# A change to a kernel

A Trainium2 kernel in raw Bass. Each change is traced through the code before it is run; then its result is given, and at the end why.

## The inputs

The reference program's inputs, by name, type and shape:

~~~text
x: float32 [6250, 256]
src: int32 [200000]
dst: int32 [200000]
edge_weight: float32 [200000]
L0_gnn_W1: float32 [256, 256]
L0_gnn_W2: float32 [256, 256]
L0_mix_wq: float32 [256, 256]
L0_mix_wk: float32 [256, 256]
L0_mix_wv: float32 [256, 256]
L0_mix_wo: float32 [256, 256]
L0_mix_bo: float32 [256]
L0_mix_ln_k_g: float32 [64]
L0_mix_ln_k_b: float32 [64]
L0_mix_ln_v_g: float32 [64]
L0_mix_ln_v_b: float32 [64]
L0_ffn_gate_w: float32 [256, 16]
L0_ffn_gate_b: float32 [16]
L0_ffn_w1: float32 [16, 256, 512]
L0_ffn_b1: float32 [16, 512]
L0_ffn_w2: float32 [16, 512, 256]
L0_ffn_b2: float32 [16, 256]
L0_ffn_gamma: float32 [256]
L0_ffn_beta: float32 [256]
~~~

## The kernel

This version passes the check below. Parts that the changes do not touch are left out, as marked.

~~~python
from contextlib import ExitStack
import concourse.bass as bass
from concourse import mybir
F32 = mybir.dt.float32
I32 = mybir.dt.int32
ALU = mybir.AluOpType
ACT = mybir.ActivationFunctionType
AX = mybir.AxisListType
P = 128
N = 6250
D = 256
E = 200000
T = -(-N // P)
NP = T * P
HD = 64
H2 = 2 * D // HD
X = 16
FF = 512
ST = (2 * NP) // P + X - 1
NO_SLOT = 1 << 20
RW = D + 4
NONE = 2 * NP
EPS = 1e-5
REG = NP + P
CT = 7
NC = T // CT
assert NC * CT == T and T % 2 == 1 and ST % 2 == 1
QT = 4
QK = 6
Q = P // QT
UG = QT * QK
GU = 34
HK = 3
HB = 3
STEPS = GU * QK
NU = 25
KB = 30
# ... lines 38 to 44 stand in the diff
C0 = GU * UG
DC = NU * KB
NCH = C0 + DC + 2
EP = NCH * P
CG = 1
DG = NCH // 2
RING = 4
SLOTS = RING * QT
BLD = 3
CREDIT = 24
AHEAD = 4
FAR = 1.0e6
FG = 8
FR = NCH // FG
FSTEPS = 2 * (FR * T + 1)
MMP = 112
MMC = NCH // MMP
# ... lines 62 to 68 stand in the diff
        self.eng, self.sem, self.at, self.n = eng, sem, 0, 0
    def link(self, ins):
        ins.then_inc(self.sem, 1)
        self.n += 1
        self.eng.wait_ge(self.sem, self.at + self.n)
    def post(self, ins):
        ins.then_inc(self.sem, 1)
        self.n += 1
    def until(self, back):
        self.eng.wait_ge(self.sem, self.at + (self.n - back))
    def turn(self, i, per):
        self.at = self.base + i * per
        self.n = 0
    def enter(self):
        self.base = self.at + self.n
    def leave(self, turns, per):
        assert self.n == per, self.n
        self.at, self.n = self.base + turns * per, 0
def in_pairs(eng, half, tile):
    for b in range(2):
        tile(b, b, 0, False)
    with eng.Fori(1, half) as j:
        for b in range(2):
            tile(j * 2 + b, b, j, False)
    tile(half * 2, 0, half, True)
def in_turns(eng, n, slots, tile):
    for b in range(slots):
        tile(b, b, 0)
    with eng.Fori(1, n // slots) as j:
        for b in range(slots):
            tile(j * slots + b, b, j)
    for i in range(n // slots * slots, n):
        tile(i, i % slots, i // slots)
def wait_from(eng, sem, value):
    if not isinstance(value, int) or value > 0:
        eng.wait_ge(sem, value)
def cols(a, start, n):
    return a[:, start:start + n] if isinstance(start, int) else a[:, bass.ds(start, n)]
def gps_layer(nc, x, src_t, dst_t, dst_g, wt_t, w1t, gw2, wq, wkv_t, wo_t, bo, kv_g, kv_b,
              gate_w, gate_b, w1, b1_t, w2, b2, gamma, beta, out):
    with ExitStack() as ctx:
# ... lines 110 to 116 left out
        bank = [sums[:, 0:512], sums[:, 512:1024]]
        bank += [ctx.enter_context(nc.psum_tensor(f"bank{n}", [P, 512], F32))[:] for n in range(2, 8)]
        bld, app, plg, pld = [bank[2], bank[3], bank[5]], bank[4], bank[6], bank[7]
        kvt, kvm, kvs = bank[2], bank[3], bank[5]
# ... lines 121 to 131 left out
        build = sb("build", [P, LR * P + MR * WT + WT])
# ... lines 133 to 165 left out
        mva = sb("mva", [P, T, 2])
        sda = sb("sda", [P, T])
        rsa = sb("rsa", [P, T])
        nba = sb("nba", [P, T])
        dkg = sb("dkg", [P, GU * QT])
        dkr = sb("dkr", [P, GU * QT])
        dk0 = sb("dk0", [P, GU + NU])
        reg = sb("reg", [P, 6])
        slab = pa[:, 0:T * P]
        slab3 = slab.rearrange("p (s q) -> p s q", q=P)
        gath = [pa[:, T * P + k * D:T * P + (k + 1) * D] for k in range(SLOTS)]
        lohot = [build[:, k * P:(k + 1) * P] for k in range(LR)]
        mvs = [build[:, LR * P + k * WT:LR * P + (k + 1) * WT] for k in range(MR)]
        iotaw = build[:, LR * P + MR * WT:]
        SCRATCH = NCH + 4 * DC
        tab = t1s[:, NCH + DC:NCH + 3 * DC]
        lo, nkey = tab[:, 0:DC], tab[:, DC:2 * DC]
        off = t1s[:, NCH + 3 * DC:SCRATCH].bitcast(I32)
        dgr = build[0:MMP, 0:MMC * P].bitcast(I32).rearrange("p (c e) -> p c e", e=P)
        w1t_s = build[:, 2560:3072].rearrange("p (a n) -> p a n", a=2)
        gw2_s = build[:, 3072:3584].rearrange("p (a n) -> p a n", a=2)
        dsti = t1s[:, 0:NCH].bitcast(I32)
        srcd = t1s[:, NCH:NCH + DC].bitcast(I32)
        g0 = T * P
        ext = pa[:, g0:g0 + 2 * NCH].bitcast(I32).rearrange("p (c m) -> p c m", m=2)
        bp = build[:, 3600:3600 + DC]
        src_i = build[:, 4400:4400 + DC].bitcast(I32)
        exc = build[:, 0:DC]
        dtmp = build[:, 850:850 + NU]
        gmx = build[:, 900:900 + GU * QT]
        gwd = build[:, 1050:1050 + GU * QT]
        umx = build[:, 1190:1190 + GU]
        run_row = build[:, 1230:1231]
        gmn = pa[0:1, g0 + 3200:g0 + 3200 + 2 * FR].bitcast(I32).rearrange("o (m g) -> o m g", m=2)
        cnt = build[0:1, 1250:1251 + FR]
        one_row = build[0:1, 1650:1651 + FR]
# ... lines 202 to 215 stand in the diff
        bo_s, bet, gam = (after[:, 1024 + k * D:1024 + (k + 1) * D] for k in range(3))
        gw = after[:, 1792:1824].rearrange("p (a n) -> p a n", a=2)
        gb = after[:, 1824:1840]
        XR = 4
        YR = 2 * CT
        xin = [pa[:, b * D:(b + 1) * D] for b in range(XR)]
        xnr = [pa[:, 1024 + b * D:1024 + (b + 1) * D] for b in range(XR)]
        xT4 = [pa[:, 2048 + b * 512:2560 + b * 512] for b in range(2)]
        x1s = [pa[:, 3072 + b * D:3072 + (b + 1) * D] for b in range(XR)]
        yT = [pa[:, 4096 + b * D:4096 + (b + 1) * D].rearrange("p (a q) -> p a q", a=2) for b in range(2)]
        yk = pa[:, 6664:6664 + YR * RW].rearrange("p (q w) -> p q w", w=RW)
        y3 = t1s[:, 0:T * RW].rearrange("p (q w) -> p q w", w=RW)
        blank = build[:, 1024:1284]
        def batch(k, n=1):
            a = build[:, 1284 + k * CT * X:1284 + (k + n) * CT * X]
            return a.rearrange("p (k q e) -> p k q e", k=n, e=X) if n > 1 else a.rearrange("p (q e) -> p q e", e=X)
        lgs = batch(0, 2)
        ne = batch(2)
        ohx = batch(3, 2)
        mask = batch(5)
        msq = batch(6)
        rank = batch(7)
        prod = batch(8, 2)
        tix = build[:, 2404:2404 + CT]
        mrow = build[:, 2418:2418 + X]
        posf = build[:, 2434:2434 + 2 * CT].rearrange("p (q k) -> p q k", k=2)
        iota_x = iota_n[:, 0:X]
        eoff = build[:, 2448:2464]
        fr = [build[:, 2464 + 4 * b:2468 + 4 * b] for b in range(XR)]
        fmv = [build[:, 2480 + 2 * b:2482 + 2 * b] for b in range(XR)]
        st6 = build[:, 2488:2494]
        pidx = [sb(f"pidx{b}", [P, CT, 2], I32) for b in range(2)]
        mxa = sb("mxa", [P, T, 2])
        pw = [sb(f"pw{k}", [P, T]) for k in range(2)]
        we1 = [pa[:, b * 2048:b * 2048 + 1024].rearrange("p (a f) -> p a f", a=2) for b in range(2)]
        we2 = [pa[:, b * 2048 + 1024:b * 2048 + 2048].rearrange("p (a f) -> p a f", a=4) for b in range(2)]
# ... lines 252 to 288 left out
        s_m_ld = [sem(f"s_m_ld{b}") for b in range(2)]; s_m_tp = sem("s_m_tp"); s_m_xT = sem("s_m_xT")
        s_m_mm = sem("s_m_mm"); s_m_sq = sem("s_m_sq"); s_m_var = sem("s_m_var"); s_m_sd = sem("s_m_sd")
        s_m_r = sem("s_m_r"); s_m_kvn = sem("s_m_kvn"); s_m_acc = sem("s_m_acc"); s_wkv = sem("s_wkv")
# ... lines 292 to 302 left out
        s_f_ld = [sem(f"s_f_ld{b}") for b in range(FS)]; s_f_xb = sem("s_f_xb"); s_f_ln = sem("s_f_ln")
        s_f_var = sem("s_f_var"); s_f_r = sem("s_f_r"); s_f_sd = sem("s_f_sd")
        s_f_out = sem("s_f_out"); s_f_st = [sem(f"s_f_st{b}") for b in range(FS)]
        def tile_of(step, shift):
            return nc.s_assert_within(step + shift, 0, T - 1,
                                      skip_runtime_bounds_check_because="it is a tile number")
        def first_row(eng):
            return (eng.value_load(flo[0:1, 0:1], min_val=0, max_val=FR),
                    eng.value_load(flo[0:1, 1:2], min_val=1, max_val=FR + 1))
        def row_of(first, j):
            return nc.s_assert_within(first + j, 0, FR, skip_runtime_bounds_check_because="the rows end with the last")
        def row_steps(eng, r):
            return (eng.value_load(cols(fst, r, 1), min_val=0, max_val=FSTEPS),
                    eng.value_load(cols(fst, r + 1, 1), min_val=1, max_val=FSTEPS))
        def total(eng):
            return eng.value_load(fst[0:1, FR + 1:FR + 2], min_val=1, max_val=FSTEPS)
        def window_of(eng, q):
            return eng.value_load(t0_i[0:1, q:q + 1], min_val=0, max_val=T - 2)
        SLOT1 = (("m", 7), ("m", 14), ("m", 21), ("m", 29), ("p", 1), ("p", 3), ("p", 4), ("p", 6), ("p", 2))
        SLOT2 = (("p", 0), ("p", 1), ("p", 2), ("p", 3), ("p", 4), ("p", 5), ("p", 6), ("p", 3), ("p", 6))
        def steps_at(i, where, n, layer):
            if layer:
                first, after = STEPS * max(i - 1, 0) // (NU - 1), STEPS * i // (NU - 1)
            else:
                first, after = STEPS * i // NU, STEPS * (i + 1) // NU
            assert after - first <= len(SLOT1)
            slots = sorted((SLOT2 if layer else SLOT1)[:after - first])
            return [first + k for k, slot in enumerate(slots) if slot == (where, n)]
        made, halves_at = HB, {}
        for i in range(NU):
            for p in range(CT):
                before = STEPS * i // NU + sum(len(steps_at(i, "m", m, 0)) for m in range(KB))
                before += sum(len(steps_at(i, "p", q, 0)) for q in range(p))
                if made < STEPS // HK and HK * (made - HB) + HK <= before:
                    halves_at[i, p] = made
                    made += 1
# ... lines 339 to 346 stand in the diff
            return slab[:, p * CT * P:(p + 1) * CT * P]
        early = [(srcs[:], src_t[:, 0:C0]), (srcd, src_t[:, C0:C0 + DC]), (dsti, dst_t[:, 0:NCH]), (wts[:], wt_t[:, 0:C0]),
                 (tabs[0][:, 2, :], wt_t[:, C0:C0 + KB]), (tabs[1][:, 2, :], wt_t[:, C0 + KB:C0 + 2 * KB]),
                 (w1t_s, w1t.rearrange("(a p) n -> p a n", p=P)), (gw2_s, gw2.rearrange("(a p) n -> p a n", p=P))]
        late = [(wkv, wkv_t.rearrange("(a p) n -> p a n", p=P)), (kvg, kv_g.partition_broadcast(P)),
                (kvb, kv_b.partition_broadcast(P)), (wq_s, wq.rearrange("(a p) n -> p a n", p=P)),
                (wo_s, wo_t.rearrange("(a p) n -> p a n", p=P)), (bo_s, bo.partition_broadcast(P)),
                (bet, beta.partition_broadcast(P)), (gam, gamma.partition_broadcast(P)),
                (gw, gate_w.rearrange("(a p) n -> p a n", p=P)), (gb, gate_b.partition_broadcast(P))]
        def tails(eng, half):
            for e in range(half, X, 2):
                end = eng.value_load(ends[0:1, e:e + 1], min_val=e * REG, max_val=e * REG + NP)
                eng.dma_start(ys_d[bass.ds(end, P), :], blank).then_inc(s_zs, 16)
        def half_of(eng):
            return eng.value_load(pairs[0:1, 0:1], min_val=NP // P - 1, max_val=ST // 2 - 1) + 1
        def expert(eng, i):
            return eng.value_load(cols(eid, i, 1), min_val=0, max_val=X)
        def new_expert(eng, e, ready, load):
            eng.nop(nofuse=True)
            with eng.If(e < X):
                load(nc.s_assert_within(e, 0, X - 1, skip_runtime_bounds_check_because="just compared"))
            with eng.Else():
                eng.sem_inc(ready, 32)
        def w1_load(eng, e, b):
            def load(e):
                eng.dma_start(we1[b], w1[bass.ds(e, 1), :, :].rearrange("o (a p) f -> p (o a) f", p=P)
                              ).then_inc(s_e_w1[b], 16)
                eng.dma_start(be1[b], b1_t[bass.ds(e, 1), :, :].rearrange("o p a -> p (o a)")
                              ).then_inc(s_e_w1[b], 16)
            new_expert(eng, e, s_e_w1[b], load)
        def w2_load(eng, e, b):
            def load(e):
                eng.dma_start(we2[b], w2[bass.ds(e, 1), :, :].rearrange("o (a p) f -> p (o a) f", p=P)
                              ).then_inc(s_e_w2[b], 16)
                eng.dma_start(be2[b], b2[bass.ds(e, 1), :].rearrange("o d -> (o d)").partition_broadcast(P)
                              ).then_inc(s_e_w2[b], 16)
# ... lines 383 to 385 left out
        def _(sp):
            sp.dma_start(dgr, dst_g.rearrange("g c e -> (g c) e").rearrange("(p c) e -> p c e", p=MMP)).then_inc(s_sch_ld, 16)
            def block_rows(t, c):
                return t[c * (CT * P):(c + 1) * (CT * P), :].rearrange("(q p) d -> p q d", p=P)
            def block_sb(t, c):
                return t[:, c * (CT * D):(c + 1) * (CT * D)].rearrange("p (q d) -> p q d", d=D)
            for c in range(NC):
                sp.dma_start(block_sb(t0s, c), block_rows(x, c)).then_inc(s_x[c], 16)
            sp.wait_ge(s_sch, 1)
            sp.dma_start(sched_d.rearrange("(p c) m -> p c m", c=MMC), mnmx[:]).then_inc(s_sch_st, 16)
            sp.wait_ge(s_sch_st, 16)
            sp.dma_start(ext, sched_d.rearrange("c m -> (c m)").partition_broadcast(P)
                         .rearrange("p (c m) -> p c m", m=2)).then_inc(s_sch_ld, 16)
            for c in range(NC):
                sp.wait_ge(s_xn, c + 1)
                sp.dma_start(block_rows(xn_d, c), block_sb(t0s, c)).then_inc(s_xst, 16)
            sp.wait_ge(s_tab, 1)
            sp.dma_start(tab_d, tab).then_inc(s_tst, 16)
            sp.dma_start(off_d, off[0:1, :]).then_inc(s_tst, 16)
            sp.wait_ge(s_tst, 32)
            def turn_tables(i):
                b = i % TABS
                sp.wait_ge(s_lo, (i - TABS) * KB + KB)
                sp.wait_ge(s_mv, (i - TABS) * KB + KB)
                c = i * KB
                sp.dma_start(tabs[b][:, 0:2, :], tab_d.rearrange("p (k c) -> p k c", k=2)[:, :, c:c + KB]).then_inc(s_tl[b], 16)
                sp.dma_start(tabs[b][:, 2, :], wt_t[:, C0 + c:C0 + c + KB]).then_inc(s_tl[b], 16)
                sp.dma_start(offs[b][:], off_d[:, c:c + KB]).then_inc(s_tl[b], 16)
            for i in range(NU):
                sp.wait_ge(s_bev, i * KB + KB + BLD)
                if i + TABS < NU:
                    turn_tables(i + TABS)
                for p in range(CT):
                    sp.dma_start(rows(slab_d, i)[:, p * CT * P:(p + 1) * CT * P], plane(p)).then_inc(s_slab[p], 16)
            def xn_load(u, b):
                sp.dma_start(xno[b], rows(xn_d, u)).then_inc(s_m_ld[b], 16)
            def slab_load(i, p):
                sp.dma_start(plane(p), rows(slab_d, i)[:, p * CT * P:(p + 1) * CT * P]).then_inc(s_slab[p], 16)
            sp.wait_ge(s_bmm, NU * KB + CREDIT)
# ... lines 425 to 430 stand in the diff
                slab_load(0, p)
            sp.wait_ge(s_acc, 1)
            for c in range(NC):
                sp.dma_start(block_rows(h1_d, c), block_sb(t1s, c)).then_inc(s_h1, 16)
            for i in range(NU):
                for p in range(CT):
# ... lines 437 to 448 stand in the diff
                if u >= XR:
                    sp.wait_ge(s_d_tp, u - XR + 1)
                sp.dma_start(xnr[b], rows(xn_d, u)).then_inc(s_d_in[b], 16)
                if u >= XR:
                    sp.wait_ge(s_d_x1, u - XR + 1)
                sp.dma_start(xin[b], rows(x, u)).then_inc(s_d_in[b], 16)
            for u in range(T):
                x_load(u)
            sp.wait_ge(s_blank, 2)
            sp.dma_start(ys_d[X * REG:X * REG + (X - 1) * P, :].rearrange("(p r) w -> p r w", p=P),
                         blank.unsqueeze(1).broadcast_to([P, X - 1, RW])).then_inc(s_zs, 16)
            sp.wait_ge(s_ends, 1)
            tails(sp, 0)
            sp.wait_ge(s_eid, 1)
            sp.wait_ge(s_kept, T)
            half = half_of(sp)
            for b in range(2):
                w1_load(sp, expert(sp, b), b)
            sp.wait_ge(s_r_all, 1)
            sp.wait_ge(s_zs, 16 * (1 + X))
            def slot_row(i):
                return sp.value_load(cols(erow, i, 1), min_val=0, max_val=X * REG + (X - 2) * P)
            def y_load(row, b):
                sp.dma_start(ys[b], ys_d[bass.ds(row, P), :]).then_inc(s_e_x[b], 16)
            for b in range(2):
                y_load(slot_row(b), b)
            def e_turn(i, b, n, last):
                e = expert(sp, i + 2)
                row = slot_row(i + 2)
                sp.wait_ge(s_e_yT, i + 1)
                y_load(row, b)
                sp.wait_ge(s_e_h, i + 1)
                sp.wait_ge(s_e_hT, i + 1)
                w1_load(sp, e, b)
            in_pairs(sp, half - 1, e_turn)
            sp.wait_ge(s_e_st[0], half * 16 + 16)
            sp.wait_ge(s_e_st[1], half * 16)
            sp.nop(nofuse=True)
# ... lines 487 to 495 left out
        def _(pool):
# ... lines 497 to 528 left out
            def all_rows(layer, table):
# ... lines 530 to 532 left out
                with pool.Fori(0, n_rows) as j:
# ... lines 534 to 536 left out
                    pool.nop(nofuse=True)
# ... lines 538 to 541 left out
                    pool.nop(nofuse=True)
# ... lines 543 to 547 left out
                pool.nop(nofuse=True)
# ... lines 549 to 574 left out
            def e_scatter(i, b, n, last):
                pool.wait_ge(s_e_ev, i + 1)
                pool.nop(nofuse=True)
# ... lines 578 to 581 left out
            def c_tile(i, b, n):
# ... lines 583 to 586 left out
                pool.nop(nofuse=True)
# ... lines 588 to 590 left out
        def _(act):
# ... lines 592 to 600 left out
            act.activation(dstf[:], dsti[:, 0:C0], ACT.Copy).then_inc(s_dst, 1)
# ... lines 602 to 609 left out
                c = i * KB + m
                a = mvs[c % MR]
                if m == 0 and i >= TABS:
                    act.wait_ge(s_tl[i % TABS], 48 * (i // TABS))
                act.wait_ge(s_bmm, c - MR + 1 + CREDIT)
                k = chunk_at(m)
                act.activation(a, iotaw, ACT.Abs, bias=tabs[i % TABS][:, 1, k:k + 1]).then_inc(s_mt, 1)
                act.wait_ge(s_mt, c + 1)
                act.activation(a, a, ACT.Relu, bias=ones[:, 0:1], scale=-1.0).then_inc(s_mv, 1)
            def blanks(i, p):
                act.wait_ge(s_ap, i * CT + p + 1)
                act.wait_ge(s_slab[p], i * 16 + 16)
                act.activation(plane(p), zero[:].broadcast_to([P, CT * P]), ACT.Copy).then_inc(s_z, 1)
            def takes(steps, layer):
                for s in steps:
                    if s % QK == QK - 1:
                        u = s // QK
                        g = GU * layer + u
                        act.wait_ge(s_hu, STEPS * layer + s + 1)
                        wait_from(act, s_plg, g)
                        act.nop(nofuse=True)
                        act.activation(ob[0][:], bank[u % 2][:, 0:D], ACT.Copy).then_inc(s_obg, 1)
            def take_dense(i, layer):
                d = NU * layer + i
                act.wait_ge(s_ap, d * CT + CT)
                wait_from(act, s_pld, d)
                act.nop(nofuse=True)
                act.activation(ob[1][:], app[:, 0:D], ACT.Copy).then_inc(s_obd, 1)
            act.wait_ge(s_pool, 9)
            act.wait_ge(s_tab, 1)
            for m in range(EARLY_MV):
                moving(0, m)
            for i in range(NU):
                for m in range(KB):
                    if m + EARLY_MV < KB:
                        moving(i, m + EARLY_MV)
# ... lines 646 to 681 stand in the diff
                act.wait_ge(s_d_tp, u + 1)
                if u >= 2:
                    act.wait_ge(s_d_mm, u - 1)
                act.activation(xT4[u % 2], bank[u % 2], ACT.Copy).then_inc(s_d_oT, 1)
            def root(u):
                act.wait_ge(s_d_var, u + 1)
                f = fr[u % XR]
                act.activation(f[:, 1:2], f[:, 0:1], ACT.Sqrt).then_inc(s_d_sd, 1)
            def norm_y(u):
                act.wait_ge(s_d_rs, u + 1)
                if u >= YR:
                    act.wait_ge(s_sc[u % YR], 32 * (u // YR))
                f = fr[u % XR]
                for to in (y3[:, u, 0:D], yk[:, u % YR, 0:D]):
                    ins = act.activation(to, x1s[u % XR], ACT.Identity, bias=f[:, 3:4], scale=f[:, 2:3])
                ins.then_inc(s_d_y, 1)
            def y_turned(u):
                act.wait_ge(s_d_yt, u + 1)
                if u >= 2:
                    act.wait_ge(s_d_lg, u - 1)
                act.activation(yT[u % 2], bank[4][:, 0:D].rearrange("p (a q) -> p a q", a=2), ACT.Copy
                               ).then_inc(s_d_yT, 1)
            act.wait_ge(s_acc2, 1)
            for v in range(T + 3):
                if 0 <= v - 2 < T:
                    root(v - 2)
                if v - 3 >= 0:
                    y_turned(v - 3)
                if v < T:
                    x_turned(v)
                if 0 <= v - 2 < T:
                    norm_y(v - 2)
            act.wait_ge(s_ends, 1)
            tails(act, 1)
            act.wait_ge(s_pd, 1)
            act.activation(pw[1][:], pw[1][:], ACT.Exp).then_inc(s_exp, 1)
# ... lines 718 to 730 left out
            def e_turned(i, b):
                act.wait_ge(s_e_tp, i + 1)
                act.activation(cols(places, i, 1), ys[b][:, D:D + 1], ACT.Copy)
                act.activation(eyT[b], bank[b][:, 0:D].rearrange("p (a q) -> p a q", a=2), ACT.Copy
# ... lines 735 to 760 left out
        def _(pe):
            def transpose(ps, row_tile, signal=None):
                for a in range(2):
                    ins = pe.transpose(ps[:, a * P:(a + 1) * P], row_tile[:, a * P:(a + 1) * P], ident[:])
                if signal is not None:
                    ins.then_inc(signal, 1)
# ... lines 767 to 812 left out
            def place_dense(i, layer):
                d = NU * layer + i
                pe.wait_ge(s_obd, d + 1)
                pe.wait_ge(s_hpd, 2 * d + 2)
                wait_from(pe, s_pad, d)
                for h in range(2):
                    ins = pe.matmul(pld[:, h * D:(h + 1) * D], hotp[1][h][:], ob[1][:], start=True, stop=True)
                ins.then_inc(s_pld, 1)
            def all_gathered(steps, layer):
                for s in steps:
                    gathered(s, layer)
                    if s % QK == 1 and s > QK:
                        place_gathered(s // QK - 1, layer)
            def all_rows(layer):
                first, n_rows = first_row(pe)
                steps = total(pe)
                with pe.Fori(0, n_rows) as j:
                    r = row_of(first, j)
                    before, after = row_steps(pe, r)
                    pe.wait_ge(s_fg, (n_rows + j + 1 if layer else j + 1) * (16 * FG))
                    pe.nop(nofuse=True)
                    with pe.Fori(before, after) as step:
                        pe.wait_ge(s_fo, step + steps + 1 if layer else step + 1)
                        for k in range(FG):
                            ins = pe.matmul(bank[0][:, 0:D], hot[k], gath[k], start=k == 0, stop=k == FG - 1)
                        ins.then_inc(s_fm, 1)
            for i in range(NU):
                for m in range(KB):
                    build_chunk(i * KB + m)
                    if m == 2 and i > 0:
                        place_dense(i - 1, 0)
                    all_gathered(steps_at(i, "m", m, 0), 0)
                for p in range(CT):
                    apply(i, p, t0s, 0)
                    all_gathered(steps_at(i, "p", p, 0), 0)
            place_gathered(GU - 1, 0)
# ... lines 849 to 869 stand in the diff
            def mix_in():
                pe.wait_ge(s_wc, 1)
                for p in range(2):
                    ins = pe.matmul(kvm[:, p * D:(p + 1) * D], kvT[:, p, :], wo_s[:, p, :], start=True, stop=True)
                ins.then_inc(s_w, 1)
            def mix_out():
                pe.wait_ge(s_wc, 2)
                for i in range(2):
                    for p in range(2):
                        ins = pe.matmul(kvt[:, i * D:(i + 1) * D], wq_s[:, p, i * P:(i + 1) * P], t1[:, p, :],
# ... lines 880 to 907 stand in the diff
            pe.wait_ge(s_wc, 3)
            pe.wait_ge(s_acc2, 1)
            def turn_in(u):
                b = u % XR
                pe.wait_ge(s_d_in[b], 32 * (u // XR + 1))
                if u >= 2:
                    pe.wait_ge(s_d_oT, u - 1)
                transpose(bank[u % 2], t0s[:, u * D:(u + 1) * D])
                transpose(bank[u % 2][:, D:2 * D], xnr[b], s_d_tp)
            def x1_mm(u):
                pe.wait_ge(s_d_oT, u + 1)
                if u >= 2:
                    pe.wait_ge(s_d_x1, u - 1)
                xt = xT4[u % 2].rearrange("p (a q) -> p a q", a=4)
                to = bank[2 + u % 2][:, 0:D]
                for a in range(2):
                    pe.matmul(to, xt[:, a, :], w12[:, a, :], start=a == 0, stop=False)
                for a in range(2):
                    ins = pe.matmul(to, xt[:, 2 + a, :], mixm[:, a, :], start=False, stop=a == 1)
                ins.then_inc(s_d_mm, 1)
            def turn_y(u):
                pe.wait_ge(s_d_y, u + 1)
                if u >= 1:
                    pe.wait_ge(s_d_yT, u)
                transpose(bank[4], y3[:, u, :], s_d_yt)
            def gate_mm(u):
                pe.wait_ge(s_d_yT, u + 1)
                q = u % CT
                if u >= 2 * CT and q == 0:
                    pe.wait_ge(s_r_mask, u // CT - 1)
                for a in range(2):
                    ins = pe.matmul(bank[5 + u // CT % 2][:, q * X:(q + 1) * X], yT[u % 2][:, a, :], gw[:, a, :],
                                    start=a == 0, stop=a == 1)
                ins.then_inc(s_d_lg, 1)
            def rank_mm(c):
                pe.wait_ge(s_r_mask, c + 1)
# ... lines 944 to 995 left out
        def _(dve):
# ... lines 997 to 1006 left out
            link(dve.tensor_reduce(mnmx[:, :, 0], dgr, AX.X, ALU.min))
            dve.tensor_reduce(mnmx[:, :, 1], dgr, AX.X, ALU.max).then_inc(s_sch, 1)
# ... lines 1009 to 1041 left out
            link(dve.tensor_reduce(dkg[:], by_run(ext[:, 0:C0, 0]), AX.X, ALU.min))
            link(dve.tensor_reduce(gmx, by_run(ext[:, 0:C0, 1]), AX.X, ALU.max))
            link(dve.tensor_reduce(dk0[:, 0:GU], by_row(dkg[:]), AX.X, ALU.min))
            link(dve.tensor_reduce(umx, by_row(gmx), AX.X, ALU.max))
            link(dve.tensor_reduce(dkd, lows, AX.X, ALU.min))
            link(dve.tensor_tensor(gwd, gmx, dkg[:], ALU.subtract))
            link(dve.tensor_tensor(umx, umx, dk0[:, 0:GU], ALU.subtract))
            link(dve.tensor_reduce(reg[:, 0:1], gwd, AX.X, ALU.max))
            link(dve.tensor_reduce(reg[:, 2:3], umx, AX.X, ALU.max))
# ... lines 1051 to 1055 left out
            link(dve.tensor_reduce(reg[:, 1:2], exc, AX.X, ALU.max))
# ... lines 1057 to 1059 left out
            link(dve.tensor_reduce(reg[:, 4:5], apart, AX.XY, ALU.min))
# ... lines 1061 to 1099 left out
            link(dve.tensor_reduce(gmn[:, 0, :], ext_rows[:, :, :, 0], AX.X, ALU.min))
            link(dve.tensor_reduce(gmn[:, 1, :], ext_rows[:, :, :, 1], AX.X, ALU.max))
# ... lines 1102 to 1125 left out
            def offsets(i):
                if i >= TABS:
                    dve.wait_ge(s_tl[i % TABS], 48 * (i // TABS))
                return nc.values_load_multi_w_load_instructions(
                    offs[i % TABS][0:1, :], engines=[mybir.EngineType.DVE], min_val=0, max_val=P - W,
                    skip_runtime_bounds_check_because="it is bounded by the subtraction from the span's end")[1]
# ... lines 1132 to 1164 left out
            def place_add(k, q, table):
# ... lines 1166 to 1169 left out
                dve.nop(nofuse=True)
# ... lines 1171 to 1175 left out
            def dense_hots(i, layer):
                place_hots(1, GU + i, NU * layer + i, s_pld, s_hpd)
# ... lines 1178 to 1214 left out
                lo_hot(0, m)
            dve.wait_ge(s_t1z, 2)
            at = offsets(0)
            for i in range(NU):
                for m in range(KB):
                    add_chunk(i, m, at)
                    if m + EARLY_LO < KB:
                        lo_hot(i, m + EARLY_LO)
                    all_gathered(steps_at(i, "m", m, 0), 0, t1s)
                if i < NU - 1:
                    at = None
                    at = offsets(i + 1)
                for p in range(CT):
                    if p == 0 and i > 0:
                        place_add(1, GU + i - 1, t1s)
                    if (i, p) in halves_at:
                        half_hots(halves_at[i, p])
                    all_gathered(steps_at(i, "p", p, 0), 0, t1s)
                    if i < NU - 1:
                        for m in range(p * 4, min(EARLY_LO, (p + 1) * 4)):
                            lo_hot(i + 1, m)
                    if p == 3:
                        dense_hots(i, 0)
            dve.wait_ge(s_wl, 16 * len(late))
            wv = wkv.rearrange("p a (h c) -> p (a h) c", c=HD)
            link(dve.tensor_reduce(hsum, wv, AX.X, ALU.add))
            link(dve.tensor_scalar(hsum, hsum, 1.0 / HD, None, ALU.mult))
            dve.tensor_tensor(wv, wv, hsum.unsqueeze(2).broadcast_to([P, 2 * H2, HD]), ALU.subtract
                              ).then_inc(s_wkv, 1)
            place_add(0, GU - 1, t1s)
            place_add(1, GU + NU - 1, t1s)
            all_rows(0, t1s)
            mark(s_acc)
            for k in range(2):
                half_hots(STEPS // HK + k)
            dve.wait_ge(s_ap, CT * NU)
# ... lines 1251 to 1257 stand in the diff
            def kv_norm(u):
# ... lines 1259 to 1273 stand in the diff
                for h in range(4):
                    p, o = h // 2, (h % 2) * HD
                    link(dve.tensor_scalar(kvT[o:o + HD, p, o:o + HD], kvs[o:o + HD, p * P + o:p * P + o + HD],
                                           1.0 / N, None, ALU.mult))
                mark(s_wc)
            def mix_mid():
                dve.wait_ge(s_w, 2)
                link(dve.tensor_copy(t1.rearrange("p a n -> p (a n)"), kvm))
                mark(s_wc)
            def mix_out():
                dve.wait_ge(s_w, 3)
# ... lines 1285 to 1307 stand in the diff
            place_add(1, GU + NU - 1, t0s)
            all_rows(1, t0s)
            dve.wait_ge(s_ap, 2 * CT * NU)
            link(dve.memset(y3[:, :, D:RW], 0.0))
            link(dve.tensor_copy(y3[:, :, D], tok[:]))
            link(dve.memset(yk[:, :, D:RW], 0.0))
            mark(s_acc2)
            dve.memset(blank[:, 0:D], 0.0).then_inc(s_blank, 1)
            dve.memset(blank[:, D:RW], float(NONE)).then_inc(s_blank, 1)
            link(dve.tensor_scalar(eoff, iota_x, float(REG), None, ALU.mult))
            link(dve.memset(mrow, 0.0))
            def x1_rows(u):
                b = u % XR
                dve.wait_ge(s_d_mm, u + 1)
                dve.wait_ge(s_d_in[b], 32 * (u // XR + 1))
                if u >= XR:
                    dve.wait_ge(s_d_y, u - XR + 1)
                    dve.wait_ge(s_kept, u - XR + 1)
                link(dve.tensor_tensor(x1s[b], bank[2 + u % 2][:, 0:D], xin[b], ALU.add))
                dve.tensor_tensor(x1s[b], x1s[b], bo_s, ALU.add).then_inc(s_d_x1, 1)
                dve.wait_ge(s_d_x1, u + 1)
                link(dve.bn_stats(st6, x1s[b]))
                link(dve.bn_aggr(fmv[b], st6))
                dve.tensor_scalar(fr[b][:, 0:1], fmv[b][:, 1:2], EPS, None, ALU.add).then_inc(s_d_var, 1)
            def scale_y(u):
                f = fr[u % XR]
                dve.wait_ge(s_d_sd, u + 1)
                link(dve.reciprocal(f[:, 2:3], f[:, 1:2]))
                dve.scalar_tensor_tensor(out=f[:, 3:4], in0=fmv[u % XR][:, 0:1], scalar=-1.0, in1=f[:, 2:3],
                                         op0=ALU.mult, op1=ALU.mult).then_inc(s_d_rs, 1)
            def over_tiles(a):
                return a.unsqueeze(1).broadcast_to([P, CT, X])
            def over_experts(a):
                return a.unsqueeze(2).broadcast_to([P, CT, X])
            def choose(c):
                dve.wait_ge(s_d_lg, CT * (c + 1))
# ... lines 1344 to 1347 left out
                for k in range(2):
                    link(dve.tensor_reduce(tmx[:, :, k], lgs[:, k], AX.X, ALU.max))
# ... lines 1350 to 1352 left out
                    link(dve.tensor_reduce(tix, ne, AX.X, ALU.min))
# ... lines 1354 to 1362 left out
            def places_of(c):
# ... lines 1364 to 1371 left out
                for k in range(2):
                    link(dve.tensor_tensor(prod[:, k], ohx[:, k], rank, ALU.mult))
                    link(dve.tensor_reduce(posf[:, :, k], prod[:, k], AX.X, ALU.add))
# ... lines 1375 to 1394 left out
            link(dve.tensor_reduce(tcol[:, 0:1], ne1, AX.X, ALU.add))
            link(dve.tensor_tensor(ne1, ne1, nt_f[:, 0, :], ALU.mult))
            link(dve.tensor_reduce(tcol[:, 1:2], ne1, AX.X, ALU.add))
# ... lines 1398 to 1425 left out
            def c_tile(i, b, n):
# ... lines 1427 to 1445 left out
                if first:
                    own.until(0)
                    link(dve.bn_stats(st6, c[0]))
                    dve.nop(nofuse=True)
# ... lines 1450 to 1504 left out
~~~

## The check

Each version is built for the chip and then run in the instruction-level simulator with its race detector on. The run must end, and the outputs must be finite and agree with the reference within bounds. A version can fail by a data race, a semaphore race, a deadlock, NaN or inf, wrong values, a read of memory that it has not written, or a refusal by the build. The simulator fills memory that was never written with NaN and refuses most reads of bytes that still belong to an earlier tile.

## Change 1, to the kernel above

~~~diff
--- before.py
+++ after.py
@@ -38,7 +38,7 @@
 LR = 24
 MR = 18
 EARLY_LO = 24
-EARLY_MV = 14
+EARLY_MV = 18
 TABS = 2
 W = 7
 WT = W * T
@@ -62,7 +62,7 @@
 assert EP >= E and 2 * DG == NCH and MMP * MMC == NCH and FR * FG == NCH
 KV = 2
 KVT = (T - 1) // KV
-assert KV * KVT + 1 == T and KVT < NU
+assert KV * KVT + 1 == T and KVT == NU - 1
 assert KB % 2 == 0 and EARLY_LO <= LR and EARLY_MV <= MR and QK % HK == 0 and FG * P <= HB * HK * P
 class Links:
     def __init__(self, eng, sem):
@@ -202,14 +202,14 @@
         cum = build[0:1, 2050:2051 + FR]
         wkv = build[:, 0:1024].rearrange("p (a n) -> p a n", a=2)
         kvg, kvb = build[:, 1024:1536], build[:, 1536:2048]
-        sq, kvn = build[:, 2048:2560], build[:, 2560:3072]
+        kvn = [build[:, 2048 + b * 512:2560 + b * 512] for b in range(2)]
         xno = [build[:, 3072 + b * D:3072 + (b + 1) * D] for b in range(2)]
-        xT = build[:, 3584:3840].rearrange("p (a q) -> p a q", a=2)
+        xT = [build[:, 5896 + b * D:6152 + b * D].rearrange("p (a q) -> p a q", a=2) for b in range(2)]
         after = build[:, 4024:5896]
         r8 = after[:, 1840:1856].rearrange("p (m h) -> p m h", m=2)
         hsum = after[:, 1856:1872]
-        t1 = sq.rearrange("p (a n) -> p a n", a=2)
-        kvT = kvn[:, 0:D].rearrange("p (a n) -> p a n", a=2)
+        t1 = kvn[1].rearrange("p (a n) -> p a n", a=2)
+        kvT = kvn[0][:, 0:D].rearrange("p (a n) -> p a n", a=2)
         mixm = build[:, 0:512].rearrange("p (a n) -> p a n", a=2)
         wq_s = after[:, 0:512].rearrange("p (a n) -> p a n", a=2)
         wo_s = after[:, 512:1024].rearrange("p (a n) -> p a n", a=2)
@@ -339,8 +339,23 @@
         assert made == STEPS // HK
         def chunk_at(m):
             return m // 2 + m % 2 * (KB // 2)
-        def kv_of(i):
-            return KV if i < KVT else 1 if i == KVT else 0
+        PROJ0 = {1: 0, 3: 1, 5: 2}
+        def proj_at(i, p):
+            if i == 0:
+                return PROJ0.get(p)
+            return {1: 2 * i + 1, 4: 2 * i + 2}.get(p) if i < KVT else None
+        def turn_at(i, p):
+            if i == 0 and p < 5:
+                return {0: 0, 1: 1, 3: 2}.get(p)
+            return {5: proj_at(i + 1, 1), 1: proj_at(i, 4)}.get(p)
+        def norm_at(i, p):
+            return proj_at(i, p - 1) if i == 0 else proj_at(i, p - 2)
+        def sum_at(i, p):
+            if i == 0:
+                return {4: 0, 6: 1}.get(p)
+            if i == 1 and p == 0:
+                return 2
+            return {6: proj_at(i, 1), 2: proj_at(i - 1, 4) if i > 1 else None}.get(p)
         def rows(t, i):
             return t[i * P:(i + 1) * P, :] if isinstance(i, int) else t[bass.ds(i * P, P), :]
         def plane(p):
@@ -425,6 +440,7 @@
             for to, given in late:
                 sp.dma_start(to, given).then_inc(s_wl, 16)
             xn_load(0, 0)
+            xn_load(1, 1)
             for p in range(CT):
                 sp.wait_ge(s_slab[p], 16 * NU)
                 sp.wait_ge(s_ap, CT * (NU - 1) + p + 1)
@@ -437,12 +453,10 @@
                     sp.wait_ge(s_ap, i * CT + CT * NU + p + 1)
                     if i < NU - 1:
                         slab_load(i + 1, p)
-                    if kv_of(i) == KV:
-                        if p == 0:
-                            xn_load(i * KV + 1, 1)
-                        if p == 3:
-                            sp.wait_ge(s_m_tp, i * KV + 1)
-                            xn_load(i * KV + 2, 0)
+                    u = turn_at(i, p)
+                    if u is not None and u + 2 < T:
+                        sp.wait_ge(s_m_tp, u + 1)
+                        xn_load(u + 2, u % 2)
             sp.wait_ge(s_acc2, 1)
             def x_load(u):
                 b = u % XR
@@ -646,36 +660,33 @@
                     takes(steps_at(i, "m", m, 0), 0)
                 for p in range(CT):
                     if i < NU - 1:
-                        for m in range(p * 2, min(EARLY_MV, (p + 1) * 2)):
+                        for m in range(8 + 2 * (p - 1) if p else 0, min(EARLY_MV, 8 + 2 * p)):
                             moving(i + 1, m)
                         blanks(i, p)
                     takes(steps_at(i, "p", p, 0), 0)
                 take_dense(i, 0)
             def turned(u):
                 act.wait_ge(s_m_tp, u + 1)
+                wait_from(act, s_m_mm, u - 1)
                 act.nop(nofuse=True)
-                act.activation(xT, kvt[:, 0:D].rearrange("p (a q) -> p a q", a=2), ACT.Copy).then_inc(s_m_xT, 1)
+                act.activation(xT[u % 2], kvt[:, 0:D].rearrange("p (a q) -> p a q", a=2), ACT.Copy
+                               ).then_inc(s_m_xT, 1)
             def squares(u):
                 act.wait_ge(s_m_mm, u + 1)
+                wait_from(act, s_m_acc, u - 1)
                 act.nop(nofuse=True)
-                act.activation(sq, kvm, ACT.Square).then_inc(s_m_sq, 1)
+                act.activation(kvn[u % 2], kvm, ACT.Square).then_inc(s_m_sq, 1)
             def roots(u):
                 act.wait_ge(s_m_var, u + 1)
                 act.activation(r8[:, 1, :], r8[:, 0, :], ACT.Sqrt).then_inc(s_m_sd, 1)
             act.wait_ge(s_acc, 1)
             for i in range(NU):
-                u, kv = i * KV, kv_of(i)
                 for p in range(CT):
-                    if p == 0 and kv:
-                        turned(u)
-                    if p == 1 and kv:
-                        squares(u)
-                        roots(u)
-                    if p == 3 and kv == KV:
-                        turned(u + 1)
-                    if p == 4 and kv == KV:
-                        squares(u + 1)
-                        roots(u + 1)
+                    if norm_at(i, p) is not None:
+                        squares(norm_at(i, p))
+                        roots(norm_at(i, p))
+                    if turn_at(i, p) is not None:
+                        turned(turn_at(i, p))
                     takes(steps_at(i, "p", p, 1), 1)
                 take_dense(i, 1)
             def x_turned(u):
@@ -849,21 +860,26 @@
             place_dense(NU - 1, 0)
             all_rows(0)
             def kv_in(u):
-                h = u % KV
-                pe.wait_ge(s_m_ld[h], u // KV * 16 + 16)
+                h = u % 2
+                pe.wait_ge(s_m_ld[h], u // 2 * 16 + 16)
+                wait_from(pe, s_m_xT, u)
                 transpose(kvt, xno[h], s_m_tp)
             def kv_proj(u):
                 pe.wait_ge(s_m_xT, u + 1)
-                pe.wait_ge(s_wkv, 1)
+                if u == 0:
+                    pe.wait_ge(s_wkv, 1)
+                else:
+                    pe.wait_ge(s_m_r, (u - 1) * 5 + 3)
                 for a in range(2):
-                    ins = pe.matmul(kvm, xT[:, a, :], wkv[:, a, :], start=a == 0, stop=a == 1)
+                    ins = pe.matmul(kvm, xT[u % 2][:, a, :], wkv[:, a, :], start=a == 0, stop=a == 1)
                 ins.then_inc(s_m_mm, 1)
             def kv_sum(u):
                 m = N - (T - 1) * P if u == T - 1 else P
                 pe.wait_ge(s_m_kvn, u + 1)
+                kn = kvn[u % 2]
                 for p in range(2):
-                    ins = pe.matmul(kvs[:, p * P:(p + 1) * P], kvn[0:m, D + p * P:D + (p + 1) * P],
-                                    kvn[0:m, p * P:(p + 1) * P], start=u == 0 and p == 0, stop=False,
+                    ins = pe.matmul(kvs[:, p * P:(p + 1) * P], kn[0:m, D + p * P:D + (p + 1) * P],
+                                    kn[0:m, p * P:(p + 1) * P], start=u == 0 and p == 0, stop=False,
                                     skip_group_check=True)
                 ins.then_inc(s_m_acc, 1)
             pe.wait_ge(s_acc, 1)
@@ -880,28 +896,21 @@
                                         start=p == 0, stop=p == 1)
                 ins.then_inc(s_w, 1)
             for i in range(NU):
-                u, kv = i * KV, kv_of(i)
                 for p in range(CT):
                     apply(i, p, t1s, 1)
                     if p == 1 and i > 0:
                         place_dense(i - 1, 1)
                     all_gathered(steps_at(i, "p", p, 1), 1)
-                    if p == 0 and kv:
-                        kv_in(u)
-                    if p == 1 and kv:
-                        kv_proj(u)
+                    if sum_at(i, p) is not None:
+                        kv_sum(sum_at(i, p))
+                    if proj_at(i, p) is not None:
+                        kv_proj(proj_at(i, p))
+                    if turn_at(i, p) is not None:
+                        kv_in(turn_at(i, p))
                     if p == 4 and i == KVT:
                         mix_in()
-                    if p == 3 and kv:
-                        kv_sum(u)
-                    if p == 3 and kv == KV:
-                        kv_in(u + 1)
-                    if p == 4 and kv == KV:
-                        kv_proj(u + 1)
                     if p == 6 and i == KVT:
                         mix_out()
-                    if p == 6 and kv == KV:
-                        kv_sum(u + 1)
             place_gathered(GU - 1, 1)
             place_dense(NU - 1, 1)
             all_rows(1)
@@ -1251,7 +1260,7 @@
             link(dve.memset(t0s[:], 0.0))
             def kv_vars(u):
                 dve.wait_ge(s_m_sq, u + 1)
-                dve.tensor_reduce(r8[:, 0, :], sq.rearrange("p (h c) -> p h c", c=HD), AX.X, ALU.add
+                dve.tensor_reduce(r8[:, 0, :], kvn[u % 2].rearrange("p (h c) -> p h c", c=HD), AX.X, ALU.add
                                   ).then_inc(s_m_r, 1)
                 dve.wait_ge(s_m_r, u * 5 + 1)
                 dve.tensor_scalar(r8[:, 0, :], r8[:, 0, :], 1.0 / HD, EPS, ALU.mult, ALU.add).then_inc(s_m_var, 1)
@@ -1259,15 +1268,14 @@
                 dve.wait_ge(s_m_sd, u + 1)
                 dve.reciprocal(r8[:, 1, :], r8[:, 1, :]).then_inc(s_m_r, 1)
                 dve.wait_ge(s_m_r, u * 5 + 2)
-                wait_from(dve, s_m_acc, u)
-                dve.nop(nofuse=True)
-                dve.tensor_tensor(kvn.rearrange("p (h c) -> p h c", c=HD),
+                kn = kvn[u % 2]
+                dve.tensor_tensor(kn.rearrange("p (h c) -> p h c", c=HD),
                                   kvm.rearrange("p (h c) -> p h c", c=HD),
                                   r8[:, 1, :].unsqueeze(2).broadcast_to([P, H2, HD]), ALU.mult).then_inc(s_m_r, 1)
                 dve.wait_ge(s_m_r, u * 5 + 3)
-                dve.tensor_tensor(kvn, kvn, kvg, ALU.mult).then_inc(s_m_r, 2)
+                dve.tensor_tensor(kn, kn, kvg, ALU.mult).then_inc(s_m_r, 2)
                 dve.wait_ge(s_m_r, u * 5 + 5)
-                dve.tensor_tensor(kvn, kvn, kvb, ALU.add).then_inc(s_m_kvn, 1)
+                dve.tensor_tensor(kn, kn, kvb, ALU.add).then_inc(s_m_kvn, 1)
             def mix_in():
                 dve.wait_ge(s_m_acc, T)
                 link(dve.memset(kvT, 0.0))
@@ -1285,23 +1293,19 @@
                 link(dve.tensor_copy(mixm.rearrange("p a n -> p (a n)"), kvt))
                 mark(s_wc)
             for i in range(NU):
-                u, kv = i * KV, kv_of(i)
                 for p in range(CT):
                     all_gathered(steps_at(i, "p", p, 1), 1, t0s)
                     if p == 2 and i > 0:
                         place_add(1, GU + i - 1, t0s)
+                    if norm_at(i, p) is not None:
+                        kv_vars(norm_at(i, p))
+                        kv_norm(norm_at(i, p))
+                    if p == 3:
+                        dense_hots(i, 1)
                     if p == 4 and i == KVT:
                         mix_in()
-                    if p == 1 and kv:
-                        kv_vars(u)
-                        kv_norm(u)
                     if p == 5 and i == KVT:
                         mix_mid()
-                    if p == 3:
-                        dense_hots(i, 1)
-                    if p == 4 and kv == KV:
-                        kv_vars(u + 1)
-                        kv_norm(u + 1)
                     if p == 6 and i == KVT:
                         mix_out()
             place_add(0, GU - 1, t0s)
~~~

### Trace

1. The diff in order:
- `EARLY_MV` goes from 14 to 18 (`MR` = 18 slots of `mvs`); the assert becomes `KVT == NU - 1`.
- `sq` and the single `kvn` become `kvn[0]` 2048:2560 and `kvn[1]` 2560:3072; `xT` becomes a pair at 5896:6152 and 6152:6408 of `build`; `t1` and `kvT` are renamed onto `kvn[1]` and `kvn[0]`.
- `kv_of` gives way to `proj_at`, `turn_at`, `norm_at`, `sum_at`.
- SP loads `xn_load(1, 1)` early, then `u + 2` after `s_m_tp`.
- ACT: new early ranges for `moving`; `turned` and `squares` gain waits on `s_m_mm` and `s_m_acc`.
- PE: `kv_in` waits on `s_m_xT`, `kv_proj` on `s_m_r`; banks 2, 3 and 5 as before.
- DVE: `kv_norm` loses its wait on `s_m_acc`; `dense_hots` follows the norm.

2. Constants. T = 49, KVT = 24, NU = 25, so the assert holds, as does `EARLY_MV <= MR`. `build` ends at 3072 + 6174 + 343 = 9589 and does not grow. The `xT` pair ends at 6408, beyond `after` (5896) and below `iotaw` (9246).

3. Does every early `moving` still occur once? The range at p = 0 is 0..7, then 8–9, 10–11, 12–13, 14–15, 16–17, and at p = 6 it is empty. The m loop starts at m + 18 and runs to 29. All 30 chunks occur once, in order, so `act.wait_ge(s_mt, c + 1)` keeps its count.

4. Can the fuller ring deadlock? `moving` waits for `c - MR + 1 + CREDIT`. In the prologue c = 17 asks for 24, the credit itself; the line that gives the credit is left out, but the layer's drain total `NU * KB + CREDIT` fits a full initial credit. In the middle, `moving(i, m + 18)` asks that chunk m be finished. PE's chunk m uses an operand made 18 chunks before, and ACT reaches `takes` at m only afterwards, while PE's `all_gathered` at m also follows `build_chunk`. A `place_gathered` at step s needs ACT's take of s - 2; m slots hold one step each, so that take lies in an earlier slot. At the turn's end `moving(i + 1, 17)` asks for (i+1)·30 chunks, all issued by PE before its p loop. The tables for i + 1 were requested by SP in turn i - 1. There is no cycle in the printed lines.

5. The schedule by hand. Projections: (0,1) 0, (0,3) 1, (0,5) 2; (1,1) 3, (1,4) 4; ...; (23,1) 47, (23,4) 48. Turns: (0,0) 0, (0,1) 1, (0,3) 2, (0,5) 3; (1,1) 4, (1,5) 5; ...; (23,1) 48; `turn_at(23, 5)` is `proj_at(24, 1)`, None. Norms: (0,2), (0,4), (0,6), then (i,3) and (i,6). Sums: (0,4) 0, (0,6) 1, (1,0) 2, (1,6) 3, (2,2) 4, (2,6) 5, ..., (23,6) 47, (24,2) 48. Each kind covers 0..48 once and in order, so `s_m_acc` reaches 49 before `mix_in` at (24,4).

6. Loads. `xn_load(1, 1)` follows the `s_bmm` drain, so `mvs` readers of 3328:3584 are done. Is `xn_d` stored by then? Rows 128..255 lie in block 0 of seven 128-row tiles, stored by the same DMA as row tile 0, so tile 1 has the same ordering as the existing load. Later loads wait for `s_m_tp >= u + 1`: `kv_in(u)` has read `xno[u % 2]` and had awaited its load, so one DMA is in flight per semaphore. `kv_in(2)` expects 32 on `s_m_ld[0]`; `kv_in(48)` expects 400 = 25 loads. The last load, at u = 46, is for 48.

7. Banks. Could `kv_in(u)` overwrite `kvt` under ACT? `wait_from(pe, s_m_xT, u)` makes `turned(u - 1)` finish first. Could `kv_proj(u)` overwrite `kvm` under DVE? `s_m_r` steps 1, 2, 3, 5 per tile on one engine that waits between the steps; `(u - 1) * 5 + 3` means the multiply reading `kvm` has ended, and that multiply follows the square through `s_m_var` and `s_m_sd`. The Trainium skill's PSUM page makes same-bank access by two engines an error; both banks are guarded. The `kvs` bank keeps a single `start` at u = 0, p = 0.

8. Pair buffers. `turned(u)` waits `s_m_mm >= u - 1`: projection u - 2 has read `xT[u % 2]`. `squares(u)` waits `s_m_acc >= u - 1`: sum u - 2 has read `kvn[u % 2]`. DVE's removed `s_m_acc` wait is carried through `s_m_sq`, since it touches that buffer only after this square. The in-place multiply follows the reduction by `s_m_r >= u * 5 + 1` and the next waits. First writes to `xT` follow `s_m_tp`, hence PE's old reads of `mvs`. `r8` is reused only after `s_m_sd` and the next `s_m_var`.

9. Do the placements deadlock? (0,3): projection 1 needs `s_m_r >= 3`, norm 0 at (0,2). (0,6): norm 2 needs `s_m_acc >= 1`, sum 0 at (0,4). (1,0): sum 2 needs norm 2. (1,4): projection 4 needs 18, norm 3 at (1,3). (1,6): norm 4 needs sum 2. (2,6): norm 6 needs acc 5, sum 4 at (2,2). (23,4): projection 48 needs 238, norm 47 at (23,3). Each comes from an earlier p. SP's wait on `s_m_tp` is met at the same p by a `kv_in` that needs older loads and, by its wait on `s_m_xT`, `turned(u - 1)` from an earlier p.

10. Norms now sit in p = 3 and 6, which can hold two gather steps. ACT stays in `roots` until DVE finishes `all_gathered` of that p. A place there with step s needs the take of s - 2; with at most two adjacent steps per slot, that take is in an earlier p, already issued. `dense_hots` after the norm waits for placements made at p = 1. The inner lines of DVE's gather are left out.

11. Tail. `mix_in` clears `kvn[0]` after all 49 sums; `t1` in `kvn[1]` was last read by sum 47. `mixm` overwrites `wkv` after projection 48.

12. The riskiest new access is the square of tile u into `kvn[u % 2]`, closed by `wait_from(act, s_m_acc, u - 1)`; next is the projection into `kvm`, closed by the `s_m_r` wait. No fault follows from the printed lines, so a pass is forecast, with doubt left to the hidden gather and credit lines.

Verdict before the run: it passes the check (chance of passing: 88 in 100).

### Result

The version passed the check.

## Why change 1 passed

A near version failed with a data race:

~~~text
PsumBankConflict: PSUM bank conflict (core 0): Activation READ(bank2) and the earlier PE WRITE(bank2) both use PSUM bank 2, partitions 0-31, and nothing orders them: the earlier instruction is PE instruction #2932 and engine Activation is only synchronized with PE instructions through #2930.
Prior Instruction I-19577 :  PE Matmult out=[dt.float32@bank2_set+384:[[512, 128], [1, 128]]] in=[dt.float32@ident_set:[[128, 128], [1, 128]], dt.float32@build_set+3456:[[9589, 128], [1, 128]]] start_tensor_calc=True stop_tensor_calc=True is_transpose=True tile_size=(128, 128) tile_position=(0, 0)  update:S[s_m_tp]++1
[cut]
~~~

From that version to this one (the hunks that bear on the fault; 3 others are left out):

~~~diff
--- before.py
+++ after.py
@@ -346,8 +346,7 @@
             return {1: 2 * i + 1, 4: 2 * i + 2}.get(p) if i < KVT else None
         def turn_at(i, p):
-            if i == 0 and p in (0, 2):
-                return {0: (0, 1), 2: (2,)}[p]
-            u = {5: proj_at(i + 1, 1), 1: proj_at(i, 4) if i else None}.get(p)
-            return () if u is None else (u,)
+            if i == 0 and p < 5:
+                return {0: 0, 1: 1, 3: 2}.get(p)
+            return {5: proj_at(i + 1, 1), 1: proj_at(i, 4)}.get(p)
         def norm_at(i, p):
             return proj_at(i, p - 1) if i == 0 else proj_at(i, p - 2)
@@ -671,5 +670,5 @@
                 wait_from(act, s_m_mm, u - 1)
                 act.nop(nofuse=True)
-                act.activation(xT[u % 2], kvt[:, u % 2 * D:u % 2 * D + D].rearrange("p (a q) -> p a q", a=2), ACT.Copy
+                act.activation(xT[u % 2], kvt[:, 0:D].rearrange("p (a q) -> p a q", a=2), ACT.Copy
                                ).then_inc(s_m_xT, 1)
             def squares(u):
@@ -864,6 +863,6 @@
                 h = u % 2
                 pe.wait_ge(s_m_ld[h], u // 2 * 16 + 16)
-                wait_from(pe, s_m_xT, u - 1)
-                transpose(kvt[:, h * D:h * D + D], xno[h], s_m_tp)
+                wait_from(pe, s_m_xT, u)
+                transpose(kvt, xno[h], s_m_tp)
             def kv_proj(u):
                 pe.wait_ge(s_m_xT, u + 1)
~~~

The easiest place to break was PSUM bank 2, `kvt`, which PE writes by transposes and ACT reads in `turned`. The passing version runs `wait_from(pe, s_m_xT, u)` before `transpose(kvt, xno[h], s_m_tp)`. `turned(u - 1)` raises `s_m_xT` to u when its copy completes, so PE cannot write the bank while ACT still reads the tile before.

The near version split the bank into column halves, `kvt[:, h * D:h * D + D]`, and waited only for `s_m_xT` at u - 1. At (0,0) its `turn_at` gave `(0, 1)`, so PE could transpose tile 1 into the second half while ACT, released by `s_m_tp` for tile 0, read the first.

The message fits: Activation READ and PE WRITE on bank2, with the write at `bank2_set+384` from `build_set+3456`, the second 128 columns of `xno[1]`, raising `s_m_tp`. That is an odd tile, likely tile 1. ACT was synchronized only through #2930, the write was #2932.

Separate columns do not help: the Trainium skill's PSUM page makes the conflict per bank and 32-partition quadrant, not per address, and the message states the same for bank 2, partitions 0-31.

On a chip. No chip run of this version is shown, and a pass in the simulator leaves that open.

The trace in hindsight. The forecast was right, and step 7 decided it: it closed `kvt` with `wait_from(pe, s_m_xT, u)` and cited the bank rule. Step 12 instead ranked the square into `kvn[u % 2]` as riskiest and left `kvt` out of its first two; the near run failed on bank 2, though no count there is wrong.

Recounted: 30 chunks, 49 sums, 400 = 25 loads, 18, 238 and acc 5 agree with the code. 

Step 4 rested on the left-out credit line, step 10 on the left-out gather lines; the pass settles both doubts for the simulator only.

To carry over. When a pipelining change lets PE write one half of a PSUM bank while another engine reads the other half, check that a wait orders the two accesses by bank and quadrant; disjoint columns give no protection.
